# Start-up order of the routing-weight transposes in the mixture-of-experts stage, on the tensor and scalar engines

A Trainium2 kernel in raw Bass, reviewed for correctness before it was run.

## The reference

~~~python
import numpy as np
import jax
import jax.numpy as jnp
def _softmax(x, axis=-1):
    return jax.nn.softmax(x, axis=axis)
def _gelu(x):
    return jax.nn.gelu(x, approximate=True)
def _silu(x):
    return jax.nn.silu(x)
def _sigmoid(x):
    return jax.nn.sigmoid(x)
def _layernorm(x, axis=-1, eps=1e-05):
    m = jnp.mean(x, axis=axis, keepdims=True)
    v = jnp.var(x, axis=axis, keepdims=True)
    return (x - m) / jnp.sqrt(v + eps)
def _scatter_add(tgt, idx, src, axis=0):
    return tgt.at[idx].add(src)
def _segment_sum(src, seg, n):
    return jax.ops.segment_sum(src, seg, n)
kernel_name = 'mk_seq_preln_d2_jaxref_r8_c6674a'
def setup_inputs(seed: int=0):
    np.random.seed(seed)
    _w = jnp.asarray
    def _L0_attn_setup():
        import jax, jax.numpy as jnp
        import numpy as np
        D = 128
        H = 16
        DH = D // H
        B, N = (4, 128)
        key = jax.random.key(seed)
        k0, k1, k2 = jax.random.split(key, 3)
        x = jax.random.normal(k0, (B, N, D), jnp.float32)
        Wkqv = jax.random.normal(k1, (H, D, 2 * D + DH), jnp.float32) * 0.02
        bkqv = jnp.zeros((H, 2 * D + DH), jnp.float32)
        Wp = jax.random.normal(k2, (D, D), jnp.float32) * 0.02
        bp = jnp.zeros((D,), jnp.float32)
        return {'x': x, 'Wkqv': Wkqv, 'bkqv': bkqv, 'Wp': Wp, 'bp': bp}
    _L0_attn_in = _L0_attn_setup()
    def _L0_ffn_setup():
        import jax, jax.numpy as jnp
        import numpy as np
        HIDDEN = 128
        INTER = 64
        N_EXPERTS = 16
        N_GROUP = 4
        TOPK_GROUP = 2
        TOP_K = 4
        SCALING = 2.5
        def _gate(x_flat, gate_w, e_bias):
            logits = x_flat @ gate_w.T
            scores = jax.nn.sigmoid(logits)
            scores_for_choice = scores + e_bias[None, :]
            T = x_flat.shape[0]
            per_group = N_EXPERTS // N_GROUP
            grouped = scores_for_choice.reshape(T, N_GROUP, per_group)
            top2, _ = jax.lax.top_k(grouped, 2)
            group_scores = top2.sum(-1)
            _, group_idx = jax.lax.top_k(group_scores, TOPK_GROUP)
            group_mask = jax.nn.one_hot(group_idx, N_GROUP, dtype=jnp.float32).sum(1) > 0
            score_mask = jnp.repeat(group_mask, per_group, axis=-1)
            tmp_scores = jnp.where(score_mask, scores_for_choice, 0.0)
            _, topk_idx = jax.lax.top_k(tmp_scores, TOP_K)
            topk_weight = jnp.take_along_axis(scores, topk_idx, axis=1)
            topk_weight = topk_weight / (topk_weight.sum(-1, keepdims=True) + 1e-20)
            topk_weight = topk_weight * SCALING
            return (topk_idx, topk_weight)
        key = jax.random.key(seed)
        ks = jax.random.split(key, 8)
        B, S = (2, 256)
        hidden_states = jax.random.normal(ks[0], (B, S, HIDDEN), dtype=jnp.float32)
        gate_w = jax.random.normal(ks[1], (N_EXPERTS, HIDDEN), dtype=jnp.float32) * 0.02
        e_bias = jnp.zeros((N_EXPERTS,), dtype=jnp.float32)
        gate_proj = jax.random.normal(ks[2], (N_EXPERTS, INTER, HIDDEN), dtype=jnp.float32) * 0.02
        up_proj = jax.random.normal(ks[3], (N_EXPERTS, INTER, HIDDEN), dtype=jnp.float32) * 0.02
        down_proj = jax.random.normal(ks[4], (N_EXPERTS, HIDDEN, INTER), dtype=jnp.float32) * 0.02
        shared_gate_w = jax.random.normal(ks[5], (INTER, HIDDEN), dtype=jnp.float32) * 0.02
        shared_up_w = jax.random.normal(ks[6], (INTER, HIDDEN), dtype=jnp.float32) * 0.02
        shared_down_w = jax.random.normal(ks[7], (HIDDEN, INTER), dtype=jnp.float32) * 0.02
        return {'hidden_states': hidden_states, 'gate_w': gate_w, 'e_bias': e_bias, 'gate_proj': gate_proj, 'up_proj': up_proj, 'down_proj': down_proj, 'shared_gate_w': shared_gate_w, 'shared_up_w': shared_up_w, 'shared_down_w': shared_down_w}
    _L0_ffn_in = _L0_ffn_setup()
    def _L1_attn_setup():
        import jax, jax.numpy as jnp
        import numpy as np
        D_MODEL = 128
        NUM_HEADS = 16
        HEAD_DIM = D_MODEL // NUM_HEADS
        CURVATURE = 1.0
        def _hyperbolic_distance(q, k, c):
            q_norm_sq = jnp.sum(q * q, axis=-1, keepdims=True)
            k_norm_sq = jnp.sum(k * k, axis=-1)[..., None, :]
            qk = jnp.einsum('bhnd,bhmd->bhnm', q, k)
            diff_sq = q_norm_sq + k_norm_sq - 2.0 * qk
            denom = (1.0 - c * q_norm_sq) * (1.0 - c * k_norm_sq)
            denom = jnp.maximum(denom, 1e-06)
            cosh_arg = 1.0 + 2.0 * c * diff_sq / denom
            cosh_arg = jnp.maximum(cosh_arg, 1.0)
            return jnp.arccosh(cosh_arg)
        key = jax.random.key(seed)
        kx, kq, kk, kv, ko = jax.random.split(key, 5)
        B, N = (2, 256)
        s = 1.0 / np.sqrt(D_MODEL)
        return {'x': jax.random.normal(kx, (B, N, D_MODEL), dtype=jnp.float32), 'wq': jax.random.normal(kq, (D_MODEL, D_MODEL), dtype=jnp.float32) * s, 'wk': jax.random.normal(kk, (D_MODEL, D_MODEL), dtype=jnp.float32) * s, 'wv': jax.random.normal(kv, (D_MODEL, D_MODEL), dtype=jnp.float32) * s, 'wo': jax.random.normal(ko, (D_MODEL, D_MODEL), dtype=jnp.float32) * s}
    _L1_attn_in = _L1_attn_setup()
    def _L1_ffn_setup():
        import jax, jax.numpy as jnp
        import numpy as np
        B, S, D = (4, 256, 128)
        N_EXPERTS, EXPERT_SIZE = (16, 32)
        WIDTH = N_EXPERTS * EXPERT_SIZE
        key = jax.random.key(seed)
        k_x, k_w1, k_w2, k_g = jax.random.split(key, 4)
        x = jax.random.normal(k_x, (B, S, D), dtype=jnp.float32)
        w1 = jax.random.normal(k_w1, (D, WIDTH), dtype=jnp.float32) / np.sqrt(D).astype(np.float32)
        b1 = jnp.zeros((WIDTH,), dtype=jnp.float32)
        w2 = jax.random.normal(k_w2, (WIDTH, D), dtype=jnp.float32) / np.sqrt(WIDTH).astype(np.float32)
        b2 = jnp.zeros((D,), dtype=jnp.float32)
        return {'x': x, 'w1': w1, 'b1': b1, 'w2': w2, 'b2': b2}
    _L1_ffn_in = _L1_ffn_setup()
    _d = {'L0_attn_x': _L0_attn_in['x'], 'L0_attn_Wkqv': _L0_attn_in['Wkqv'], 'L0_attn_bkqv': _L0_attn_in['bkqv'], 'L0_attn_Wp': _L0_attn_in['Wp'], 'L0_attn_bp': _L0_attn_in['bp'], 'L0_ffn_gate_w': _L0_ffn_in['gate_w'], 'L0_ffn_e_bias': _L0_ffn_in['e_bias'], 'L0_ffn_gate_proj': _L0_ffn_in['gate_proj'], 'L0_ffn_up_proj': _L0_ffn_in['up_proj'], 'L0_ffn_down_proj': _L0_ffn_in['down_proj'], 'L0_ffn_shared_gate_w': _L0_ffn_in['shared_gate_w'], 'L0_ffn_shared_up_w': _L0_ffn_in['shared_up_w'], 'L0_ffn_shared_down_w': _L0_ffn_in['shared_down_w'], 'L1_attn_wq': _L1_attn_in['wq'], 'L1_attn_wk': _L1_attn_in['wk'], 'L1_attn_wv': _L1_attn_in['wv'], 'L1_attn_wo': _L1_attn_in['wo'], 'L1_ffn_w1': _L1_ffn_in['w1'], 'L1_ffn_b1': _L1_ffn_in['b1'], 'L1_ffn_w2': _L1_ffn_in['w2'], 'L1_ffn_b2': _L1_ffn_in['b2']}
    _x0 = _d['L0_attn_x']
    _d['L0_attn_x'] = jax.random.normal(jax.random.fold_in(jax.random.key(seed), 1), (32, 256, 128), dtype=_x0.dtype)
    del _x0
    return _d
def reference(L0_attn_x, L0_attn_Wkqv, L0_attn_bkqv, L0_attn_Wp, L0_attn_bp, L0_ffn_gate_w, L0_ffn_e_bias, L0_ffn_gate_proj, L0_ffn_up_proj, L0_ffn_down_proj, L0_ffn_shared_gate_w, L0_ffn_shared_up_w, L0_ffn_shared_down_w, L1_attn_wq, L1_attn_wk, L1_attn_wv, L1_attn_wo, L1_ffn_w1, L1_ffn_b1, L1_ffn_w2, L1_ffn_b2):
    def _L0_attn_ref(x, Wkqv, bkqv, Wp, bp):
        import jax, jax.numpy as jnp
        import numpy as np
        D = 128
        H = 16
        DH = D // H
        B, N = (4, 128)
        Bm, Nm, Dm = x.shape
        y = jnp.einsum('bnd,hde->bhne', x, Wkqv) + bkqv[None, :, None, :]
        k = y[..., :Dm]
        q = y[..., Dm:2 * Dm]
        v = y[..., 2 * Dm:]
        A = jnp.einsum('bhnd,bhmd->bhnm', q, k) / jnp.sqrt(jnp.float32(Dm))
        mask = jnp.tril(jnp.ones((Nm, Nm), dtype=bool))
        A = jnp.where(mask[None, None], A, -jnp.inf)
        A = jax.nn.softmax(A, axis=-1)
        sa = jnp.einsum('bhnm,bhmd->bnhd', A, v).reshape(Bm, Nm, Dm)
        return sa @ Wp + bp
    def _L0_ffn_ref(hidden_states, gate_w, e_bias, gate_proj, up_proj, down_proj, shared_gate_w, shared_up_w, shared_down_w):
        import jax, jax.numpy as jnp
        import numpy as np
        HIDDEN = 128
        INTER = 64
        N_EXPERTS = 16
        N_GROUP = 4
        TOPK_GROUP = 2
        TOP_K = 4
        SCALING = 2.5
        def _gate(x_flat, gate_w, e_bias):
            logits = x_flat @ gate_w.T
            scores = jax.nn.sigmoid(logits)
            scores_for_choice = scores + e_bias[None, :]
            T = x_flat.shape[0]
            per_group = N_EXPERTS // N_GROUP
            grouped = scores_for_choice.reshape(T, N_GROUP, per_group)
            top2, _ = jax.lax.top_k(grouped, 2)
            group_scores = top2.sum(-1)
            _, group_idx = jax.lax.top_k(group_scores, TOPK_GROUP)
            group_mask = jax.nn.one_hot(group_idx, N_GROUP, dtype=jnp.float32).sum(1) > 0
            score_mask = jnp.repeat(group_mask, per_group, axis=-1)
            tmp_scores = jnp.where(score_mask, scores_for_choice, 0.0)
            _, topk_idx = jax.lax.top_k(tmp_scores, TOP_K)
            topk_weight = jnp.take_along_axis(scores, topk_idx, axis=1)
            topk_weight = topk_weight / (topk_weight.sum(-1, keepdims=True) + 1e-20)
            topk_weight = topk_weight * SCALING
            return (topk_idx, topk_weight)
        B, S, H = hidden_states.shape
        x = hidden_states.reshape(-1, H)
        T = x.shape[0]
        topk_idx, topk_weight = _gate(x, gate_w, e_bias)
        g = jnp.einsum('th,eih->eti', x, gate_proj)
        u = jnp.einsum('th,eih->eti', x, up_proj)
        inter = jax.nn.silu(g) * u
        expert_out = jnp.einsum('eti,ehi->eth', inter, down_proj)
        sel = expert_out[topk_idx, jnp.arange(T)[:, None]]
        y = jnp.einsum('tkh,tk->th', sel, topk_weight)
        y = y.reshape(B, S, H)
        sg = hidden_states @ shared_gate_w.T
        su = hidden_states @ shared_up_w.T
        shared_out = jax.nn.silu(sg) * su @ shared_down_w.T
        return y + shared_out
    def _L1_attn_ref(x, wq, wk, wv, wo):
        import jax, jax.numpy as jnp
        import numpy as np
        D_MODEL = 128
        NUM_HEADS = 16
        HEAD_DIM = D_MODEL // NUM_HEADS
        CURVATURE = 1.0
        def _hyperbolic_distance(q, k, c):
            q_norm_sq = jnp.sum(q * q, axis=-1, keepdims=True)
            k_norm_sq = jnp.sum(k * k, axis=-1)[..., None, :]
            qk = jnp.einsum('bhnd,bhmd->bhnm', q, k)
            diff_sq = q_norm_sq + k_norm_sq - 2.0 * qk
            denom = (1.0 - c * q_norm_sq) * (1.0 - c * k_norm_sq)
            denom = jnp.maximum(denom, 1e-06)
            cosh_arg = 1.0 + 2.0 * c * diff_sq / denom
            cosh_arg = jnp.maximum(cosh_arg, 1.0)
            return jnp.arccosh(cosh_arg)
        B, N, D = x.shape
        H, Dh = (NUM_HEADS, HEAD_DIM)
        q = (x @ wq.T).reshape(B, N, H, Dh).transpose(0, 2, 1, 3)
        k = (x @ wk.T).reshape(B, N, H, Dh).transpose(0, 2, 1, 3)
        v = (x @ wv.T).reshape(B, N, H, Dh).transpose(0, 2, 1, 3)
        dist = _hyperbolic_distance(q, k, CURVATURE)
        attn = jax.nn.softmax(-dist, axis=-1)
        out = jnp.einsum('bhnm,bhmd->bhnd', attn, v)
        out = out.transpose(0, 2, 1, 3).reshape(B, N, D)
        return out @ wo.T
    def _L1_ffn_ref(x, w1, b1, w2, b2):
        import jax, jax.numpy as jnp
        import numpy as np
        B, S, D = (4, 256, 128)
        N_EXPERTS, EXPERT_SIZE = (16, 32)
        WIDTH = N_EXPERTS * EXPERT_SIZE
        h = jax.nn.relu(jnp.einsum('bsd,dw->bsw', x, w1) + b1)
        return jnp.einsum('bsw,wd->bsd', h, w2) + b2
    x = L0_attn_x
    x = x + _L0_attn_ref(_layernorm(x, axis=-1), L0_attn_Wkqv, L0_attn_bkqv, L0_attn_Wp, L0_attn_bp)
    x = x + _L0_ffn_ref(_layernorm(x, axis=-1), L0_ffn_gate_w, L0_ffn_e_bias, L0_ffn_gate_proj, L0_ffn_up_proj, L0_ffn_down_proj, L0_ffn_shared_gate_w, L0_ffn_shared_up_w, L0_ffn_shared_down_w)
    x = x + _L1_attn_ref(_layernorm(x, axis=-1), L1_attn_wq, L1_attn_wk, L1_attn_wv, L1_attn_wo)
    x = x + _L1_ffn_ref(_layernorm(x, axis=-1), L1_ffn_w1, L1_ffn_b1, L1_ffn_w2, L1_ffn_b2)
    return x
_drawn_inputs = setup_inputs
def setup_inputs(seed=0):
    import zlib
    import numpy as np
    out = dict(_drawn_inputs(seed))
    spreads = {'L0_attn_bkqv': (0.0, 0.1),
     'L0_attn_bp': (0.0, 0.1),
     'L0_ffn_e_bias': (0.0, 0.8),
     'L1_ffn_b1': (0.0, 0.512),
     'L1_ffn_b2': (0.0, 0.324)}
    factors = {'L0_attn_Wkqv': 4.913,
     'L0_ffn_gate_w': 8.0,
     'L0_ffn_gate_proj': 7.172,
     'L0_ffn_up_proj': 7.45,
     'L0_ffn_down_proj': 7.668,
     'L0_ffn_shared_gate_w': 8.0,
     'L0_ffn_shared_up_w': 8.0,
     'L0_ffn_shared_down_w': 8.0,
     'L1_attn_wq': 6.956,
     'L1_attn_wk': 6.889}
    for name, (base, spread) in spreads.items():
        noise = np.random.default_rng([zlib.crc32(name.encode()), seed]).standard_normal(out[name].shape)
        drawn = base * np.exp(spread * noise) if base else spread * noise
        out[name] = jnp.asarray(drawn.astype(out[name].dtype))
    for name, factor in factors.items():
        out[name] = (out[name] * factor).astype(out[name].dtype)
    return out
~~~

## The kernel before

This version deadlocked:

~~~text
DeadlockException: Deadlock detected!
simulate(): machine quiescent with 40 timeline(s) still parked — deadlock:
  core 0 I-7538: parked on DeviceAcquire { device: Engine { engine: PE, component: WAIT_STAGE }, role: OTHER, parts: DeviceParts { mask: 65535, mode: 0 } }
  core 0 I-7538: parked on SemWait { wait: SyncWait { sync_type: semaphore, id: 177, ant_name: Some("wT_done"), wait_mode: sem_ge_imm, wait_value: Some(1), wait_reg: None }, receive_overhead_ns: 29 }
  core 0 I-7539: parked on DeviceAcquire { device: Engine { engine: PE, component: WAIT_STAGE }, role: OTHER, parts: DeviceParts { mask: 65535, mode: 0 } }
  core 0 I-7540: parked on DeviceAcquire { device: Engine { engine: PE, component: WAIT_STAGE }, role: OTHER, parts: DeviceParts { mask: 65535, mode: 0 } }
  core 0 I-7541: parked on DeviceAcquire { device: Engine { engine: PE, component: WAIT_STAGE }, role: OTHER, parts: DeviceParts { mask: 65535, mode: 0 } }
  core 0 I-7542: parked on DeviceAcquire { device: Engine { engine: PE, component: WAIT_STAGE }, role: OTHER, parts: DeviceParts { mask: 65535, mode: 0 } }
  core 0 I-7543: parked on DeviceAcquire { device: Engine { engine: PE, component: WAIT_STAGE }, role: OTHER, parts: DeviceParts { mask: 65535, mode: 0 } }
  core 0 I-7544: parked on DeviceAcquire { device: Engine { engine: PE, component: WAIT_STAGE }, role: OTHER, parts: DeviceParts { mask: 65535, mode: 0 } }
[cut]
~~~

Parts that the change does not touch are left out, as marked.

~~~python
from contextlib import ExitStack
import concourse.bass as bass
from concourse import mybir
ALU = mybir.AluOpType
ACT = mybir.ActivationFunctionType
F32 = mybir.dt.float32
BF16 = mybir.dt.bfloat16
F32R = mybir.dt.float32r
AX_X = mybir.AxisListType.X
P = 128
H = 16
DH = P // H
N = 256
TB = N // P
VW = DH + 1
LN_EPS = 1e-5
E = 16
INTER = 64
NG = 4
EG = E // NG
TOP_K = 4
TOPK_GROUP = 2
SCALING = 2.5
PAIRS = E // 2
BLOCKS = PAIRS + 1
CHUNK = 512
TC = CHUNK // P
WIDTH = 512
WB = WIDTH // P
BIG = 1e15
TINY = 1e-15
DEN_MIN = 1e-6
C_IDENT, C_MASK, C_ZSUM, C_LAST, C_WIDTH = 0, P, 2 * P, 3 * P, 4 * P
R_BP, R_EB, R_B2, R_WIDTH = 0, P, P + E, 2 * P + E
ROWS = 32
# ... lines 36 to 43 left out
class Names:
    def __init__(self, nc, stack):
        self.nc, self.stack = nc, stack
    def sb(self, name, shape, dt=F32):
        return self.stack.enter_context(self.nc.sbuf_tensor(name, shape, dt))
    def ps(self, name, shape, dt=F32):
        return self.stack.enter_context(self.nc.psum_tensor(name, shape, dt))
    def sem(self, name):
        return self.stack.enter_context(self.nc.semaphore(name))
def load_and_fold(nc, io, keep, tiles):
    with ExitStack() as stack:
# ... lines 55 to 85 left out
        DVE_COPY, ACT_COPY, ROUND, FOLD = range(4)
# ... lines 87 to 307 left out
def causal_attention(nc, keep, batches):
    pairs = batches // 2
    PT = 2 * TB
    W2 = 2 * N
    GH = 4
    GROUPS = H // GH
    UNITS = 2 * GROUPS
    SLOTS = 3 * UNITS
    TURN_LAG, VALUE_LAG = 2, 6
    FOLD_AT = (0, 1, 2, 3)
    BACK_AT, ATTN_AT, PROJECT_AT = 5, 10, 12
    NORM_AT, XTURN_AT, VALUES_AT = 10, 14, 16
    with ExitStack() as stack:
# ... lines 321 to 566 left out
        END = pairs - 1
# ... lines 568 to 714 left out
def moe(nc, keep, tiles):
# ... lines 716 to 718 left out
    PARTS_OF_ROUTE = 7
    TAKEN = (0, 5, 11, 16, 17, 19, 23, 26)
    STEPS = TAKEN[-1]
    TURN_AT, LOGITS_AT, WEIGHTS_AT = (1, 3), (2, 4), (13, 14)
    SCORE_AT, SPLIT_AT, ROUTE_AT = 5, (2, 14), (6, 7, 8, 9, 10, 11, 12)
    RING, LAG = 3, 2
    with ExitStack() as stack:
# ... lines 726 to 734 left out
        nth = m.sb("nth", [P, T2 * E])
        run = m.sb("run", [P, T2 * E])
        test = m.sb("test", [P, T2, E])
        hi2 = m.sb("hi2", [P, T2, NG, 2])
        sum2 = m.sb("sum2", [P, T2, NG, 2])
        gscore = m.sb("gscore", [P, T2, NG])
        grank = m.sb("grank", [P, T2, NG])
        gtest = m.sb("gtest", [P, T2, NG])
        total = m.sb("total", [P, T2])
        inv = m.sb("inv", [P, T2])
        level = m.sb("level", [P, NG])
        weight = m.sb("weight", [P, T2, E])
        wT = m.sb("wT", [E, 2, CHUNK])
        w_all = m.sb("w_all", [P, 2, PAIRS, CHUNK])
        w_rows = nc.dram_tensor("w_rows", [2, E, CHUNK], F32).ap()
        x_hi = m.sb("x_hi2", [P, 2, CHUNK], F32R)
        x_lo = m.sb("x_lo2", [P, 2, CHUNK], F32R)
        act_g = m.sb("act_g", [P, RING, CHUNK])
        gated = m.sb("gated", [P, 2, CHUNK])
        inter = m.sb("inter", [P, RING, CHUNK])
        part_stats = m.sb("part_stats1", [P, TC, 6])
        part_mv = m.sb("part_mv1", [P, TC, 2])
        g_ps = [m.ps(f"eg_ps{i}", [P, 512]) for i in range(RING)]
        u_ps = [m.ps(f"eu_ps{i}", [P, 512]) for i in range(RING)]
        misc = m.ps("misc1", [P, 512])
        y_ps = m.ps("y_ps", [P, 512])
        xh_done, xh_turned, xTs_done = m.sem("xh_done1"), m.sem("xh_turned1"), m.sem("xTs_done1")
        l_ready, l_copied, scored = m.sem("l_ready"), m.sem("l_copied"), m.sem("scored")
        levels_set, step, wst_done = m.sem("levels_set"), m.sem("route_step"), m.sem("wst_done")
        w_turned, wT_done = m.sem("w_turned"), m.sem("wT_done")
        w_written, w_in = [m.sem(f"w_written{i}") for i in range(2)], [m.sem(f"w_in{i}") for i in range(2)]
        x_rounded, x_split = m.sem("x_rounded2"), m.sem("x_split")
        g_ready, u_ready = m.sem("eg_ready"), m.sem("eu_ready")
        silu_done, gated_done, inter_done = m.sem("silu_done"), m.sem("gated_done"), m.sem("inter_done")
        down_done, res_done, stats_done = m.sem("down_done"), m.sem("res_done2"), m.sem("stats_done2")
        var_done, mv_kept = m.sem("var_done2"), m.sem("mv_kept2")
        def pe_turn_x(pe, c, i):
            pe.wait_ge(xh_done, (c + 1) * TC)
            if i == 0:
                after(pe, wT_done, c - 1)
            else:
                pe.wait_ge(l_copied, c)
            for t in range(TC):
                last = nc.tensor.transpose(misc[:, t * P:(t + 1) * P], xh[:, i, t, :], keep.ident)
            last.then_inc(xh_turned, 1)
        def pe_logits(pe, c, i):
            pe.wait_ge(xTs_done, c + 1)
            for t in range(TC):
                last = nc.tensor.matmul(misc[:, t * E:(t + 1) * E], xTs[:, i, t * P:(t + 1) * P], keep.routerT[:, :],
                                        start=True, stop=True)
            last.then_inc(l_ready, 1)
        def pe_turn_weights(pe, c, i, pair, taken):
            pe.wait_ge(wst_done, pair + 1)
            after(pe, wT_done, c)
            pe.wait_ge(l_copied, taken)
            for t in range(TC):
                last = nc.tensor.transpose(misc[0:E, t * P:(t + 1) * P], weight[:, i * TC + t, :], keep.ident)
            last.then_inc(w_turned, 1)
        def pe_down(pe, n, j, q, c, first):
            pe.wait_ge(inter_done, n + 1)
            if j == 0 and not first:
                pe.wait_ge(res_done, c)
            rows = P if j < PAIRS else INTER
            for t in range(TC):
                last = nc.tensor.matmul(y_ps[:, t * P:(t + 1) * P], inter[0:rows, q, t * P:(t + 1) * P],
                                        keep.downT[0:rows, j, :], start=(j == 0 and t == 0),
                                        stop=(j == BLOCKS - 1), skip_group_check=True)
            last.then_inc(down_done, 1)
        def act_norm(act, c, i):
            after(act, xh_turned, c - 1)
            for t in range(TC):
                n = c * TC + t
                nc.scalar.activation(xh[:, i, t, :], keep.x[:, n, :], ACT.Identity, bias=keep.shift_col(n),
                                     scale=keep.rstd_col(n)).then_inc(xh_done, 1)
        def act_xT(act, c, i):
            act.wait_ge(xh_turned, c + 1)
            after(act, x_split, c - 1)
            after(act, l_ready, c - 1)
            nc.scalar.copy(xTs[:, i, :], misc[:, :]).then_inc(xTs_done, 1)
        def act_logits(act, c, i):
            act.wait_ge(l_ready, c + 1)
            nc.scalar.copy(logits[:, i * TC:(i + 1) * TC, :], misc[:, 0:TC * E].rearrange("p (t e) -> p t e", t=TC)
                           ).then_inc(l_copied, 1)
        def act_score(act, r):
            act.wait_ge(l_copied, 2 * r + 2)
            after(act, wst_done, r)
            nc.scalar.activation(score[:, :, :], logits[:, :, :], ACT.Sigmoid).then_inc(scored, 1)
        def act_wT(act, c, i):
            act.wait_ge(w_turned, c + 1)
            after(act, w_written[i], (c // 2) * 16 if isinstance(c, int) else (c - i) * 8)
            nc.scalar.copy(wT[:, i, :], misc[0:E, :]).then_inc(wT_done, 1)
        def dve_route(dve, r, part):
            taken = [r * STEPS + TAKEN[part]]
            def then(ins):
                taken[0] += 1
                ins.then_inc(step, 1)
                dve.wait_ge(step, taken[0])
            v = nc.vector
            def group_ranks(distances):
                for d in distances:
                    lo, hi = slice(0, NG - d), slice(d, NG)
                    then(v.tensor_tensor(gtest[:, :, lo], gscore[:, :, lo], gscore[:, :, hi], ALU.is_ge))
                    then(v.tensor_tensor(grank[:, :, lo], grank[:, :, lo], gtest[:, :, lo], ALU.subtract))
                    then(v.tensor_tensor(grank[:, :, hi], grank[:, :, hi], gtest[:, :, lo], ALU.add))
            def highest(tiles):
                for t in tiles:
                    last = v.max(top[:, t, :], choice[:, t, :])
                then(last)
            gs = gscore[:, :, :].rearrange("p t g -> p (t g)")
            gt = gtest[:, :, :].rearrange("p t g -> p (t g)")
            if part == 0:
                dve.wait_ge(scored, r + 1)
                bias = keep.biases[:, R_EB:R_EB + E].unsqueeze(1).to_broadcast([P, T2, E])
                then(v.tensor_tensor(choice[:, :, :], score[:, :, :], bias, ALU.add))
                half = choice[:, :, :].rearrange("p t (q a) -> p (t q) a", a=2)
                hi2f = hi2[:, :, :, :].rearrange("p t g h -> p (t g h)")
                sum2f = sum2[:, :, :, :].rearrange("p t g h -> p (t g h)")
                v.tensor_tensor(hi2f, half[:, :, 0], half[:, :, 1], ALU.max)
                then(v.tensor_tensor(sum2f, half[:, :, 0], half[:, :, 1], ALU.add))
                hi2p = hi2[:, :, :, :].rearrange("p t g h -> p (t g) h")
                sum2p = sum2[:, :, :, :].rearrange("p t g h -> p (t g) h")
                v.tensor_tensor(gs, hi2p[:, :, 0], hi2p[:, :, 1], ALU.add)
                then(v.tensor_tensor(gt, sum2p[:, :, 0], sum2p[:, :, 1], ALU.max))
                then(v.tensor_tensor(gs, gs, gt, ALU.max))
                then(v.tensor_copy(grank[:, :, :], level[:, :].unsqueeze(1).to_broadcast([P, T2, NG])))
            elif part == 1:
                group_ranks(range(1, 3))
            elif part == 2:
                group_ranks(range(3, NG))
                then(v.tensor_scalar(gtest[:, :, :], grank[:, :, :], float(TOPK_GROUP), None, ALU.is_lt))
                grouped = choice[:, :, :].rearrange("p t (g a) -> p (t g) a", g=NG)
                then(v.tensor_tensor(grouped, grouped, gt.unsqueeze(2).to_broadcast([P, T2 * NG, EG]), ALU.mult))
            elif part == 3:
                v.memset(total[:, :], 0.0)
                highest(range(T2))
            elif part == 4:
                fourth = top[:, :, TOP_K - 1:TOP_K].to_broadcast([P, T2, E])
                v.tensor_tensor(above[:, :, :], choice[:, :, :], fourth, ALU.is_gt)
                then(v.tensor_tensor(tied[:, :, :], choice[:, :, :], fourth, ALU.is_equal))
                v.tensor_reduce(total[:, :], above[:, :, :], AX_X, ALU.add)
                then(v.tensor_tensor_scan(out=nth[:, :], data0=run[:, :], data1=tied[:, :, :].rearrange("p t e -> p (t e)"),
                                          initial=0.0, op0=ALU.mult, op1=ALU.add))
            elif part == 5:
                nths = nth[:, :].rearrange("p (t e) -> p t e", e=E)
                then(v.tensor_tensor(nths, nths, total[:, :].unsqueeze(2).to_broadcast([P, T2, E]), ALU.add))
                then(v.scalar_tensor_tensor(out=tied[:, :, :], in0=nths, scalar=float(TOP_K),
                                            in1=tied[:, :, :], op0=ALU.is_le, op1=ALU.mult))
                then(v.tensor_tensor(above[:, :, :], above[:, :, :], tied[:, :, :], ALU.add))
                then(v.tensor_tensor(test[:, :, :], above[:, :, :], score[:, :, :], ALU.mult))
            else:
                then(v.tensor_reduce(total[:, :], test[:, :, :], AX_X, ALU.add))
                then(v.tensor_scalar(total[:, :], total[:, :], 1e-20, None, ALU.add))
                then(v.reciprocal(inv[:, :], total[:, :]))
                after(dve, w_turned, 2 * r)
                v.scalar_tensor_tensor(out=weight[:, :, :], in0=test[:, :, :], scalar=SCALING,
                                       in1=inv[:, :].unsqueeze(2).to_broadcast([P, T2, E]),
                                       op0=ALU.mult, op1=ALU.mult).then_inc(wst_done, 1)
            assert taken[0] == r * STEPS + TAKEN[part + 1] if isinstance(r, int) else True
        def dve_split_x(dve, c, i):
            dve.wait_ge(xTs_done, c + 1)
            after(dve, g_ready, (c - 1) * BLOCKS)
            nc.vector.tensor_copy(x_hi[:, i, :], xTs[:, i, :]).then_inc(x_rounded, 1)
            dve.wait_ge(x_rounded, c + 1)
            nc.vector.tensor_tensor(x_lo[:, i, :], xTs[:, i, :], x_hi[:, i, :], ALU.subtract).then_inc(x_split, 1)
        def dve_residual(dve, c):
            dve.wait_ge(down_done, (c + 1) * BLOCKS)
            xs = keep.x[:, bass.ds(c * TC, TC), :]
            nc.vector.tensor_tensor(xs, y_ps[:, :].rearrange("p (t d) -> p t d", t=TC), xs, ALU.add).then_inc(res_done, 1)
        def dve_stats(c):
            for t in range(TC):
                nc.vector.bn_stats(part_stats[:, t, :], keep.x[:, c * TC + t, :]).then_inc(stats_done, 1)
        def dve_aggregate(c):
            for t in range(TC):
                nc.vector.bn_aggr(part_mv[:, t, :], part_stats[:, t, :]).then_inc(var_done, 1)
        def dve_keep_moments(c):
            nc.vector.tensor_copy(keep.mv[:, bass.ds(c * TC, TC), :], part_mv[:, :, :]).then_inc(mv_kept, 1)
        with nc.Block() as block:
            @block.tensor
            def _(pe):
                for c in range(2):
                    pe_turn_x(pe, c, c)
                    pe_logits(pe, c, c)
                def body(p, first, ahead):
                    for i in range(2):
                        c = 2 * p + i
                        for j in range(BLOCKS):
                            at = i * BLOCKS + j
                            q = at % RING
                            n = c * BLOCKS + j
                            early = first and i == 0
                            if not (early and j < RING):
                                pe.wait_ge(silu_done, n - RING + 1)
                                pe.wait_ge(inter_done, n - RING + 1)
                            if j == 0:
                                pe.wait_ge(x_split, c + 1)
                            if j < PAIRS:
                                pe_split_product(nc, u_ps[q][:, :], keep.upT[0][:, j, :], keep.upT[1][:, j, :],
                                                 x_hi[:, i, :], x_lo[:, i, :], True).then_inc(u_ready, 1)
                            pe_split_product(nc, g_ps[q][:, :], keep.gateT[0][:, j, :], keep.gateT[1][:, j, :],
                                             x_hi[:, i, :], x_lo[:, i, :], True).then_inc(g_ready, 1)
                            if ahead and at in TURN_AT:
                                pe_turn_x(pe, 2 * p + 2 + TURN_AT.index(at), TURN_AT.index(at))
                            if ahead and at in LOGITS_AT:
                                pe_logits(pe, 2 * p + 2 + LOGITS_AT.index(at), LOGITS_AT.index(at))
                            if ahead and at in WEIGHTS_AT:
                                pe_turn_weights(pe, 2 * p + 2 + WEIGHTS_AT.index(at), WEIGHTS_AT.index(at), p + 1, 2 * p + 4)
                            if early and j == LAG:
                                pe_turn_weights(pe, 0, 0, 0, 2)
                                pe_turn_weights(pe, 1, 1, 0, 2)
                            if j >= LAG:
                                pe_down(pe, n - LAG, j - LAG, (at - LAG) % RING, c, early)
                            elif not early:
                                pe_down(pe, n - LAG, BLOCKS + j - LAG, (at - LAG) % RING, c - 1, False)
                over_pairs_ahead(pe, pairs, body)
                for j in range(BLOCKS - LAG, BLOCKS):
                    pe_down(pe, (chunks - 1) * BLOCKS + j, j, (BLOCKS + j) % RING, chunks - 1, False)
            @block.scalar
            def _(act):
                act_norm(act, 0, 0)
                act_xT(act, 0, 0)
                act_norm(act, 1, 1)
                act_logits(act, 0, 0)
                act_xT(act, 1, 1)
                act_logits(act, 1, 1)
                act_score(act, 0)
                def body(p, first, ahead):
                    for i in range(2):
                        c = 2 * p + i
                        for j in range(BLOCKS):
                            at = i * BLOCKS + j
                            q = at % RING
                            n = c * BLOCKS + j
                            if ahead:
                                if at < 2:
                                    act_norm(act, 2 * p + 2 + at, at)
                                if at - 1 in TURN_AT:
                                    act_xT(act, 2 * p + 2 + TURN_AT.index(at - 1), TURN_AT.index(at - 1))
                                if at - 1 in LOGITS_AT:
                                    act_logits(act, 2 * p + 2 + LOGITS_AT.index(at - 1), LOGITS_AT.index(at - 1))
                                if at - 1 in WEIGHTS_AT:
                                    act_wT(act, 2 * p + 2 + WEIGHTS_AT.index(at - 1), WEIGHTS_AT.index(at - 1))
                            if first and at == LAG:
                                act_wT(act, 0, 0)
                                act_wT(act, 1, 1)
                            act.wait_ge(g_ready, n + 1)
                            if not (first and i == 0 and j < RING):
                                act.wait_ge(inter_done, n - RING + 1)
                            if j < PAIRS:
                                nc.scalar.activation(act_g[:, q, :], g_ps[q][:, :], ACT.Silu).then_inc(silu_done, 1)
                            else:
                                nc.scalar.activation(act_g[INTER:P, q, :], g_ps[q][0:INTER, :], ACT.Silu
                                                     ).then_inc(silu_done, 1)
                            if ahead and at == SCORE_AT:
                                act_score(act, p + 1)
                over_pairs_ahead(act, pairs, body)
                nc.scalar.preload_act_table_set("sqrt_and_others")
            @block.gpsimd
            def _(pool):
                for g in range(NG):
                    nc.gpsimd.memset(level[:, g:g + 1], float(NG - 1 - g)).then_inc(levels_set, 1)
                nc.gpsimd.memset(run[:, :], 1.0).then_inc(levels_set, 1)
                pool.wait_ge(levels_set, NG + 1)
                nc.gpsimd.memset(run[:, :].rearrange("p (t e) -> p t e", e=E)[:, :, 0:1], 0.0).then_inc(levels_set, 1)
            @block.sync
            def _(sp):
                def spread_weights(p, first):
                    for i in range(2):
                        c = 2 * p + i
                        sp.wait_ge(wT_done, c + 1)
                        sp.dma_start(w_rows[i], wT[:, i, :]).then_inc(w_written[i], 16)
                        sp.wait_ge(w_written[i], 16 * (p + 1))
                        if not first:
                            sp.wait_ge(inter_done, (c - 1) * BLOCKS)
                        for e in range(2):
                            of_pairs = w_rows[i].rearrange("(j e) n -> e j n", e=2)[e]
                            sp.dma_start(w_all[e * INTER:(e + 1) * INTER, i, :, :],
                                         of_pairs.partition_broadcast(INTER)).then_inc(w_in[i], 16)
                for p in range(pairs):
                    spread_weights(p, p == 0)
            @block.vector
            def _(dve):
                dve_split_x(dve, 0, 0)
                dve.wait_ge(levels_set, NG + 2)
                for part in range(PARTS_OF_ROUTE):
                    dve_route(dve, 0, part)
                def body(p, first, ahead):
                    for i in range(2):
                        c = 2 * p + i
                        for j in range(BLOCKS):
                            at = i * BLOCKS + j
                            q = at % RING
                            n = c * BLOCKS + j
                            early = first and i == 0
                            if at == SPLIT_AT[0]:
                                dve_split_x(dve, 2 * p + 1, 1)
                            if ahead and at == SPLIT_AT[1]:
                                dve_split_x(dve, 2 * p + 2, 0)
                            if j == 3 and not early:
                                dve.wait_ge(res_done, c)
                            if j == 4 and not early:
                                dve.wait_ge(stats_done, c * TC)
                            if j == 5 and not early:
                                dve.wait_ge(var_done, c * TC)
                            dve.wait_ge(silu_done, n + 1)
                            if j < PAIRS:
                                m2 = c * PAIRS + j
                                dve.wait_ge(u_ready, m2 + 1)
                                nc.vector.tensor_tensor(gated[:, j % 2, :], u_ps[q][:, :], act_g[:, q, :],
                                                        ALU.mult).then_inc(gated_done, 1)
                                if j == 0:
                                    dve.wait_ge(w_in[i], 32 * (p + 1))
                                dve.wait_ge(gated_done, m2 + 1)
                                if not (early and j < RING):
                                    dve.wait_ge(down_done, n - RING + 1)
                                nc.vector.tensor_tensor(inter[:, q, :], gated[:, j % 2, :], w_all[:, i, j, :],
                                                        ALU.mult).then_inc(inter_done, 1)
                            else:
                                dve.wait_ge(down_done, n - RING + 1)
                                nc.vector.tensor_tensor(inter[0:INTER, q, :], g_ps[q][INTER:P, :], act_g[INTER:P, q, :],
                                                        ALU.mult).then_inc(inter_done, 1)
                            if j == 1 and not early:
                                dve_residual(dve, c - 1)
                            if j == 3 and not early:
                                dve_stats(c - 1)
                            if j == 4 and not early:
                                dve_aggregate(c - 1)
                            if j == 5 and not early:
                                dve_keep_moments(c - 1)
                            if ahead and at in ROUTE_AT:
                                dve_route(dve, p + 1, ROUTE_AT.index(at))
                over_pairs_ahead(dve, pairs, body)
                dve_residual(dve, chunks - 1)
                dve.wait_ge(res_done, chunks)
                dve_stats(chunks - 1)
                dve.wait_ge(stats_done, chunks * TC)
                dve_aggregate(chunks - 1)
                dve.wait_ge(var_done, chunks * TC)
                dve_keep_moments(chunks - 1)
def hyperbolic_attention(nc, keep, batches):
    GROUP = 4
    GROUPS = H // GROUP
    HP = H // 2
    PITCH = 64
    DROWS = 3 * DH + 4
    IROW, IROWS = 32, 6
    NORM_Q, NORM_K = 3 * DH, 3 * DH + 2
    W2 = 2 * N
    SPARE = 6
    RING = 12
    TURN = 3
    PRODUCTS = (0, 1, 2, 3)
    ROWS_BY_SCALAR = (0, 3)
    EARLY_ROWS = 5
    VALUES_AT = (2, 3, 4, 5)
    BACK_AT, ATTN_AT, PROJECT_AT = 4, 6, 7
    with ExitStack() as stack:
        m = Names(nc, stack)
        xh = m.sb("xh3", [P, TB, P])
        xTs = m.sb("xTs3", [P, N])
        sq = m.sb("sq", [P, TB, 2 * P])
        sides = m.sb("sides", [P, 2, TB, 2, H])
        signs = m.sb("signs", [P, 2, TB, 2, H])
        rows = m.sb("rows", [P, 2, TB, H, PITCH], F32R)
        rowsT = m.sb("rowsT", [P, RING, 2, N], F32R)
        u = m.sb("u", [P, RING, 2 * W2])
        spare = m.sb("spare", [P, SPARE, 2 * W2])
        v = m.sb("v3", [P, TURN, TB, H, ROWS])
        o = m.sb("o3", [P, TURN, GROUPS, N])
        rec = m.sb("rec3", [P, TB, H])
        attn = m.sb("attn3", [P, TB, P])
        attnT = m.sb("attnT3", [P, N])
        twos = m.sb("twos", [P, 4])
        part_stats = m.sb("part_stats3", [P, TB, 6])
        part_mv = m.sb("part_mv3", [P, TB, 2])
        d_ps = m.ps("d_ps", [P, 2 * W2])
        i_ps = m.ps("i_ps", [P, 2 * W2])
        o_ps = m.ps("o_ps3", [P, 512])
        r_ps = [m.ps(f"r_ps{n}", [P, 512]) for n in range(2)]
        misc = m.ps("misc3", [P, 512])
        spread = lambda at, n, form, **by: r_ps[1][:, at:at + n].rearrange(form, **by)
        norm2 = spread(0, 64, "p (j s h) -> p j s h", s=2, h=H)
        gap = spread(64, 64, "p (j s h) -> p j s h", s=2, h=H)
        inverse = spread(256, 128, "p (a j s h) -> p a j s h", a=2, s=2, h=H)
        far = spread(384, 64, "p (a j h) -> p a j h", a=2, h=H)
        S_ = m.sem
        zeroed, v_cleared, stats_done = S_("zeroed"), S_("v_cleared"), S_("stats_done3")
        var_done, mv_kept = S_("var_done3"), S_("mv_kept3")
        xh_done, xh_turned, xT_done, qkv_ready = S_("xh_done3"), S_("xh_turned3"), S_("xT_done3"), S_("qkv_ready")
        hi_done, qkv_taken = S_("hi_done"), S_("qkv_taken")
        norm2_done, split_done, gap_done = S_("norm2_done"), S_("split_done"), S_("gap_done")
        sides_done, inverse_done, masked_done, far_done = S_("sides_done"), S_("inverse_done"), S_("masked_done"), S_("far_done")
        inv_hi_done, rows_done, rows_turned, rowsT_done = S_("inv_hi_done"), S_("rows_done"), S_("rows_turned"), [S_(f"rowsT_done{n}") for n in range(2)]
        pair_ready, dist_done, u_done = S_("pair_ready"), S_("dist_done"), S_("u_done")
        raised = S_("raised")
        prod_done, root_done, sum_done, ln_done, w_done, pv_done = S_("prod_done"), S_("root_done"), S_("sum_done3"), S_("ln_done"), S_("w_done"), S_("pv_done3")
        o_copied, o_turned, rec_done, attn_done = S_("o_copied3"), S_("o_turned3"), S_("rec_done3"), S_("attn_done3")
        attn_turned, attnT_done, proj_ready, res_done = S_("attn_turned3"), S_("attnT_done3"), S_("proj_ready3"), S_("res_done3")
        def spare_user(b, p):
            return (b, p - SPARE) if p >= SPARE else (b - 1, p + SPARE if p + SPARE < HP else p)
        def slot(i, p):
            return (i * HP + p) % RING
        def next_pair(b, p, one_after):
            if p + 1 < HP:
                return b, p + 1
            return (b + 1, 0) if one_after else None
        def pe_turn_x(pe, b):
            pe.wait_ge(xh_done, (b + 1) * TB)
            after(pe, res_done, b - 3)
            after(pe, hi_done, b * TB)
            after(pe, qkv_taken, b * TB)
            for j in range(TB):
                last = nc.tensor.transpose(misc[:, j * P:(j + 1) * P], xh[:, j, :], keep.ident)
            last.then_inc(xh_turned, 1)
        def pe_qkv(pe, b, j):
            pe.wait_ge(xT_done, b + 1)
            after(pe, hi_done, b * TB + j)
            after(pe, qkv_taken, b * TB + j)
            nc.tensor.matmul(misc[:, 0:3 * P], xTs[:, j * P:(j + 1) * P], keep.qkvoT[:, 0:3, :], start=True,
                             stop=True).then_inc(qkv_ready, 1)
        def pe_turn_rows(pe, b, p):
            if p == 0:
                pe.wait_ge(rows_done, b + 1)
            after(pe, rowsT_done[p % 2], b * (HP // 2) + p // 2)
            for side in range(2):
                for j in range(TB):
                    at = (side * TB + j) * P
                    src = rows[:, side, j, 2 * p:2 * p + 2, :].rearrange("p h f -> p (h f)").bitcast(F32)
                    last = nc.tensor.transpose(r_ps[p % 2][:, at:at + P], src, keep.ident)
            last.then_inc(rows_turned, 1)
        def pe_pairs(pe, b, p, i):
            pe.wait_ge(rowsT_done[p % 2], b * (HP // 2) + p // 2 + 1)
            after(pe, dist_done, b * HP + p)
            after(pe, u_done, b * HP + p)
            for j in range(TB):
                for ps, r0, n in ((d_ps, 0, DROWS), (i_ps, IROW, IROWS)):
                    for e in range(2):
                        at = slice(e * PITCH + r0, e * PITCH + r0 + n)
                        last = nc.tensor.matmul(ps[:, e * W2 + j * N:e * W2 + (j + 1) * N],
                                                rowsT[at, slot(i, p), 1, j * P:(j + 1) * P],
                                                rowsT[at, slot(i, p), 0, :],
                                                start=True, stop=True)
            last.then_inc(pair_ready, 1)
# ... lines 1177 to 1371 left out
        END = batches - 1
# ... lines 1373 to 1679 left out
def two_blocks(nc, io, out, batches, stop=9):
    tiles = batches * TB
    with ExitStack() as stack:
# ... lines 1683 to 1698 left out
        stored = stack.enter_context(nc.semaphore("stored"))
# ... lines 1700 to 1715 left out
_INPUTS = (
# ... lines 1717 to 1721 left out
def kernel(**inputs):
# ... lines 1723 to 1728 left out
    io = {name: nc.dram_tensor(name, a.shape, mybir.dt.from_np(a.dtype), kind="ExternalInput").ap()
          for name, a in arrays.items()}
    shape = arrays["L0_attn_x"].shape
    y = nc.dram_tensor("y", shape, F32, kind="ExternalOutput").ap()
# ... lines 1733 to 1736 left out
~~~

## The change

The first pair of chunks needs its routing weights transposed and copied out of the shared PSUM bank `misc` before the look-ahead work for the next pair starts to use that bank. The change moves the two start-up calls of `pe_turn_weights` to step 1 of the first body, ahead of `pe_turn_x` for chunk 2. It moves the matching `act_wT` calls to step 1 of the scalar engine's body. The tensor engine then no longer waits for a `wT_done` count that only its own later instructions can bring about.

~~~diff
--- before.py
+++ after.py
@@ -931,17 +931,17 @@
                                 pe_split_product(nc, u_ps[q][:, :], keep.upT[0][:, j, :], keep.upT[1][:, j, :],
                                                  x_hi[:, i, :], x_lo[:, i, :], True).then_inc(u_ready, 1)
                             pe_split_product(nc, g_ps[q][:, :], keep.gateT[0][:, j, :], keep.gateT[1][:, j, :],
                                              x_hi[:, i, :], x_lo[:, i, :], True).then_inc(g_ready, 1)
+                            if first and at == 1:
+                                pe_turn_weights(pe, 0, 0, 0, 2)
+                                pe_turn_weights(pe, 1, 1, 0, 2)
                             if ahead and at in TURN_AT:
                                 pe_turn_x(pe, 2 * p + 2 + TURN_AT.index(at), TURN_AT.index(at))
                             if ahead and at in LOGITS_AT:
                                 pe_logits(pe, 2 * p + 2 + LOGITS_AT.index(at), LOGITS_AT.index(at))
                             if ahead and at in WEIGHTS_AT:
                                 pe_turn_weights(pe, 2 * p + 2 + WEIGHTS_AT.index(at), WEIGHTS_AT.index(at), p + 1, 2 * p + 4)
-                            if early and j == LAG:
-                                pe_turn_weights(pe, 0, 0, 0, 2)
-                                pe_turn_weights(pe, 1, 1, 0, 2)
                             if j >= LAG:
                                 pe_down(pe, n - LAG, j - LAG, (at - LAG) % RING, c, early)
                             elif not early:
                                 pe_down(pe, n - LAG, BLOCKS + j - LAG, (at - LAG) % RING, c - 1, False)
@@ -972,9 +972,9 @@
                                 if at - 1 in LOGITS_AT:
                                     act_logits(act, 2 * p + 2 + LOGITS_AT.index(at - 1), LOGITS_AT.index(at - 1))
                                 if at - 1 in WEIGHTS_AT:
                                     act_wT(act, 2 * p + 2 + WEIGHTS_AT.index(at - 1), WEIGHTS_AT.index(at - 1))
-                            if first and at == LAG:
+                            if first and at == 1:
                                 act_wT(act, 0, 0)
                                 act_wT(act, 1, 1)
                             act.wait_ge(g_ready, n + 1)
                             if not (first and i == 0 and j < RING):
~~~

## The check

The check is the build for the chip, then a run in the instruction-level simulator with its race detector on. The run must end, and the outputs must be finite and agree with the reference within bounds. The ways it can end:

A. it passes
B. a data race: two accesses to the same memory (SBUF, PSUM or DRAM) that nothing orders, a PSUM bank conflict among them
C. a semaphore race: a wait that different increments can meet, or an increment or clear that is not ordered with a wait and can change what the wait sees
D. deadlock or hang: instructions wait on each other for ever, whether the build finds the cycle, the simulator stops, or the run times out
E. NaN or inf turns up in an output or on the way
F. wrong values: finite, but they differ from the reference by more than the check allows
G. a read of memory that was never written or still holds another tile's data, or an access out of bounds
H. the build refuses the kernel: no space, an operand or instruction that the hardware rules do not allow, or a check of the builder such as low-precision accumulation
I. the chip stops the program with an error

## The review, before the run

**The old deadlock.** At step 1 of the first body, `pe_turn_x(pe, 2, 0)` ran `after(pe, wT_done, c - 1)`, a wait for 1. The transposes feeding `wT_done` came only at step 2. The dump's `wT_done`, `wait_value: Some(1)` fits, and it shows that `after` waits for the plain count it is given.

**Progress now.**
- At step 1 PE issues u1 and g1, then `pe_turn_weights(0)` needs `wst_done` 1 and `l_copied` 2. Both come from the ACT and DVE prologues, which need nothing more from PE.
- ACT at step 1 runs `act_norm(3,1)`, then `act_wT(0)` and `act_wT(1)`. They need `w_turned` 1 and 2, and `w_written` at 0.
- `pe_turn_weights(1)` needs `wT_done` 1, which `act_wT(0)` gives.
- ACT step 2 runs `act_xT(2)` before its `g_ready` 3 wait, so `pe_logits(2)` gets `xTs_done` 3.
- `pe_turn_x(3)` needs `l_copied` 3, from ACT step 3.
- `pe_down` for block 0 needs `inter_done` 1. DVE needs `w_in[0]` 32, and SP needs only `wT_done` 1.
- At step 13, `wst_done` 2 comes from DVE step 12.

No cycle is left.

**`misc`, one PSUM bank shared by four uses.** New PE order at step 1:
1. `pe_turn_weights(0)` writes `misc[0:E]`; `act_wT(0)` reads it and makes `wT_done` 1.
2. `pe_turn_weights(1)` waits for `wT_done` 1, writes `misc[0:E]` and makes `w_turned` 2. `act_wT(1)` then reads `misc[0:E, :]` and makes `wT_done` 2.
3. `pe_turn_x(pe, 2, 0)` writes `misc[:, 0:512]`.

Step 3 must follow the read by `act_wT(1)`, so it needs `wT_done` 2. Its guards are:
- `pe.wait_ge(xh_done, (c + 1) * TC)`, that is `xh_done` 12. `act_norm(2,0)` supplies it at ACT step 0, before either `act_wT`. `act_norm(3,1)` also precedes them, so this count says nothing about the copies.
- `after(pe, wT_done, c - 1)`, that is `wT_done` 1. `pe_turn_weights(1)` has already waited for this value.
- The `l_copied` wait belongs to the `i == 1` branch and does not apply.

Both waits are therefore already met when PE leaves the second weight transpose. PE goes straight on to overwrite all of `misc`, partitions 0 to 15 included, while ACT is released by `w_turned` 2 to read those bytes. Nothing orders the write after the read. It is also a PE write beside an ACT read in one bank and quadrant, which the Trainium skill's PSUM page lists as a collision. If undetected, chunk 1's routing weights would be mixed with normalized activations.

**Why later trips hide it.** In body p-1, `act_wT(2p+1)` runs at ACT step 15. `act_norm(2p+2)` follows at step 0 of body p on the same in-order engine. There the `xh_done` wait covers the missing count. Only the first body has the norm ahead of the weight copies.

**Other places, found safe.**
- `weight`: DVE writes it under `after(dve, w_turned, 2 * r)`; PE reads it after `wst_done`.
- `wT`: the two slots are distinct at start-up; later reuse waits for `w_written[i]`.
- `w_rows` and `w_all`: the next store follows a route that comes after DVE's `w_in` waits; the spread waits for `inter_done`.
- `g_ps`, `u_ps`, `act_g`: the ring of 3 is guarded by `silu_done` and `inter_done`.
- `xTs`: `act_xT` waits for `x_split` and `l_ready` of chunk c-2.
- `y_ps`: `res_done` precedes the next chunk's first down product.
- Shapes, dtypes and operands are unchanged; only the order moved.

**Least trust:** `after(pe, wT_done, c - 1)` in `pe_turn_x`, reached directly after the moved calls. A wait for `c` would order it, and with the new placement it would not deadlock.

Chances: A 3%, B 87%, C 2%, D 3%, E 1%, F 3%, G 0.5%, H 0.3%, I 0.2%.

Forecast: B.

## The result

The version failed with a data race.

~~~text
PsumBankConflict: PSUM bank conflict (core 0): Activation READ(misc1) and the earlier PE WRITE(misc1) both use PSUM bank 6, partitions 0-31, and nothing orders them: the earlier instruction is PE instruction #5116 and engine Activation is only synchronized with PE instructions through #5112. Two engines may not access one 2048-byte PSUM bank within the same 32-partition quadrant at the same time, reads included and whether or not their bytes overlap (here partitions 0-127 on PE and 0-15 on Activation): the bank is one single-ported RAM per partition and the hardware does not arbitrate. On trn2 the NEFF runs to completion and NRT reports TRAINIUM_NC_ERROR_TYPE_PSUM_COLLISION (NRT_EXEC_COMPLETED_WITH_ERR, code 1004), a colliding read can return corrupted data and a colliding Activation or DVE write is mostly dropped; measured for every pairing of a PE write, an Activation read or write and a DVE read or write in one block, clean across quadrants and across banks. Order the two with a semaphore wait, or put them on different banks. (neuron-cc's scheduler fences such pairs, in a pass concourse does not run; Tile serializes the accesses to each PSUM bank.)
Prior Instruction I-7554 :  PE Matmult out=[dt.float32@misc1_set+384:[[512, 128], [1, 128]]] in=[dt.float32@ident_set:[[128, 128], [1, 128]], dt.float32@xh1_set+384:[[1024, 128], [1, 128]]] start_tensor_calc=True stop_tensor_calc=True is_transpose=True tile_size=(128, 128) tile_position=(0, 0)  update:S[xh_turned1]++1
Current Instruction I-8395 : ACT TensorCopy wait:S[w_turned]>=2 out=[dt.float32@wT_set+512:[[1024, 16], [1, 512]]] in=[dt.float32@misc1_set:[[512, 16], [1, 512]]]  update:S[wT_done]++1
~~~

## The repair

A later version passed the same check. Against the failing version:

~~~diff
--- before.py
+++ after.py
@@ -765,19 +765,19 @@
         w_written, w_in = [m.sem(f"w_written{i}") for i in range(2)], [m.sem(f"w_in{i}") for i in range(2)]
         x_rounded, x_split = m.sem("x_rounded2"), m.sem("x_split")
         g_ready, u_ready = m.sem("eg_ready"), m.sem("eu_ready")
         silu_done, gated_done, inter_done = m.sem("silu_done"), m.sem("gated_done"), m.sem("inter_done")
         down_done, res_done, stats_done = m.sem("down_done"), m.sem("res_done2"), m.sem("stats_done2")
         var_done, mv_kept = m.sem("var_done2"), m.sem("mv_kept2")
         def pe_turn_x(pe, c, i):
             pe.wait_ge(xh_done, (c + 1) * TC)
             if i == 0:
-                after(pe, wT_done, c - 1)
+                after(pe, wT_done, c)
             else:
                 pe.wait_ge(l_copied, c)
             for t in range(TC):
                 last = nc.tensor.transpose(misc[:, t * P:(t + 1) * P], xh[:, i, t, :], keep.ident)
             last.then_inc(xh_turned, 1)
         def pe_logits(pe, c, i):
             pe.wait_ge(xTs_done, c + 1)
             for t in range(TC):
                 last = nc.tensor.matmul(misc[:, t * E:(t + 1) * E], xTs[:, i, t * P:(t + 1) * P], keep.routerT[:, :],
~~~

## Why

**The fault.** `misc` is one PSUM bank with several uses in turn. A PE write for the next use must wait until ACT has finished copying out the previous one. For even chunks `pe_turn_x` waits with `after(pe, wT_done, c - 1)`, and after the move that count is one too low at start-up.

PE order at step 1 of the first body:
1. `pe_turn_weights(pe, 0, 0, 0, 2)` writes `misc[0:E]` and makes `w_turned` 1. `act_wT(act, 0, 0)` reads it and makes `wT_done` 1.
2. `pe_turn_weights(pe, 1, 1, 0, 2)` waits for `wT_done` 1 through `after(pe, wT_done, c)`, writes `misc[0:E]` and makes `w_turned` 2.
3. `pe_turn_x` for chunk 2, slot 0, waits for `xh_done` 12 and `wT_done` 1, then writes all of `misc`.

Step 3 has to follow the read by `act_wT(act, 1, 1)`, which is the event that makes `wT_done` 2. Neither wait covers it. `wT_done` 1 was already required in step 2. `xh_done` 12 comes from `act_norm` at ACT step 0, and ACT runs `act_wT` only at step 1. PE can therefore overwrite the bank while, or before, ACT copies it.

**The message matches.**
- The ACT instruction has `wait:S[w_turned]>=2` and writes `wT_set+512`. That is slot 1 of `wT`, so it is `act_wT(act, 1, 1)`.
- The PE instruction reads `xh1_set+384`, writes `misc1_set+384` and updates `xh_turned1`. That is slot 0, `t = 3`, the last of the four transposes in `pe_turn_x`.
- ACT is synchronized through PE #5112 and the conflict is #5116. The four transposes of `pe_turn_x` would then be #5113 to #5116, which fits #5112 being the weight transpose that raised `w_turned` to 2.
- With three `g_ps` and three `u_ps` banks allocated before it, `misc` is bank 6. `misc[0:E]` is partitions 0-15 and the transpose covers 0-127, as printed.

**Why only the first body.** For later pairs, `act_wT` of the odd chunk runs at ACT step 15. The `act_norm` that feeds the next `pe_turn_x` comes at step 0 of the following body on the same engine. There the `xh_done` wait also covers the copy.

**The repair.** It is one line: `after(pe, wT_done, c - 1)` becomes `after(pe, wT_done, c)`. For chunk 2 PE now waits for `wT_done` 2, so both copies have completed before the bank is written again. For chunk 2p+2 it waits for 2p+2, the copy of chunk 2p+1, which is the last weight copy before this use. This is a real ordering on the completion of the reader, so it cures the fault and does not merely silence the check.

The new wait cannot close a cycle. In the first body PE has already issued both weight transposes when it reaches the wait, and nothing that ACT runs up to the two `act_wT` calls needs a later PE instruction. In later bodies the `xh_done` wait already asks for ACT to be past those copies.

The repair keeps the moved calls and needs them. With the calls at their old place, after `pe_turn_x`, a wait for 2 would stall just as the wait for 1 did (not run).

**Not settled.** The run stopped at the conflict, so it does not show what values `wT` would have held. The body of `after` is left out. The deadlock dump of the earlier version shows only that it yields a `sem_ge_imm` wait for the count given.

## On a chip

Yes. The Trainium skill's PSUM page reports that a TensorE write overlapping a ScalarE read in one bank and quadrant raises `PSUM_COLLISION` on trn2 and can return wrong data. By the code alone, a transpose that lands before the copy also puts normalized activations into chunk 1's routing weights. How often the two would overlap on a chip is not run.

## The review in hindsight

The review was right in letter, place and mechanism. The deciding step was to list what the overwrite needs, "Step 3 must follow the read by `act_wT(1)`, so it needs `wT_done` 2", and to set each wait against it with numbers. It saw that `xh_done` 12 is supplied at ACT step 0, ahead of the copies, and that `wT_done` 1 had already been waited for by the second weight transpose.

Asking why later trips are safe was just as useful. It showed that the low count had been covered by another wait through ACT's program order, and that the first body lacks that cover.

The suggestion that "A wait for `c` would order it" is the line the later version changed. No real flaw shows in the argument.

## What to carry to other kernels

When a producer is moved earlier to break a deadlock, recompute every wait that guards the next use of the same buffer. A count left over from the old order can already be met in the new one.

For a PSUM bank shared in turn, name the last reader before each write and check that some wait reaches that reader's own increment. A wait on another event of the reader's engine helps only if that event comes after the read in that engine's program order, and the first trip may order them differently from the steady state.
